# A change to a kernel

A Trainium2 kernel in raw Bass. Each change is traced through the code before it is run; then its result is given, and at the end why.

## The inputs

From the reference program:

~~~python
kernel_name = 'mk_conv_preact_d4_conv_nchw128_4a3cc7'
~~~

The reference program's inputs, by name, type and shape:

~~~text
x: float32 [8, 128, 64, 64]
L0_conv_conv_w: float32 [64, 64, 3, 3]
L0_conv_conv_b: float32 [64]
L0_conv_expand_w: float32 [64, 128]
L0_conv_concat_w: float32 [128, 64]
L0_conv_concat_b: float32 [64]
L0_conv_ln_g: float32 [64]
L0_conv_ln_b: float32 [64]
L0_conv_in_w: float32 [64, 256]
L0_conv_in_b: float32 [256]
L0_conv_conv1d_w: float32 [3, 128]
L0_conv_conv1d_b: float32 [128]
L0_conv_xproj_w: float32 [128, 36]
L0_conv_dt_w: float32 [4, 128]
L0_conv_dt_b: float32 [128]
L0_conv_A_log: float32 [128, 16]
L0_conv_D_ssm: float32 [128]
L0_conv_out_w: float32 [128, 64]
L0_conv_out_b: float32 [64]
L1_conv_w_down: float32 [128, 128, 9]
L1_conv_w_up: float32 [128, 128, 9]
L1_conv_w_right: float32 [128, 128, 9]
L1_conv_w_left: float32 [128, 128, 9]
L2_conv_w1: float32 [128, 128, 5, 1]
L2_conv_w3: float32 [128, 1, 3, 1]
L2_conv_w4: float32 [128, 3, 1, 8]
L3_conv_offset_w: float32 [27, 128, 3, 3]
L3_conv_offset_b: float32 [27]
L3_conv_dcn_w: float32 [128, 128, 3, 3]
L3_conv_dcn_b: float32 [128]
L3_conv_gamma: float32 [128]
L3_conv_beta: float32 [128]
~~~

## The kernel

This version passes the check below. Parts that the changes do not touch are left out, as marked.

~~~python
from contextlib import ExitStack
import concourse.bass as bass
import numpy as np
from concourse import mybir
F32 = mybir.dt.float32
F32R = mybir.dt.float32r
U32 = mybir.dt.uint32
ALU = mybir.AluOpType
ACT = mybir.ActivationFunctionType
AX_X = mybir.AxisListType.X
P = 128
B, H, W = 8, 64, 64
HW = H * W
CH = 512
NCH = HW // CH
ROWS = CH // W
HALF = 64
NS = 16
PADH, PADW = 3, 2
HP, WP = H + 2 * PADH, W + 2 * PADW
TAPS = 9
K1, K3, GT = 5, 3, 3
K7 = K1 + K3 - 1
CREDIT = 32
def after(eng, sem, k, lag=0):
    eng.wait_ge(sem, k + (1 + CREDIT - lag))
# ... lines 27 to 47 left out
def group_norm_scales(nc, ctx_outer, G, summed=False):
    with ExitStack() as ctx:
        tag = G.tag
        mv = ctx.enter_context(nc.sbuf_tensor(f"gn_mv{tag}", [P, B, 2], F32))
        moments = ctx.enter_context(nc.sbuf_tensor(f"gn_moments{tag}", [P, 2, B], F32))
        mean = ctx.enter_context(nc.sbuf_tensor(f"gn_mean{tag}", [P, 2, B], F32))
        var = ctx.enter_context(nc.sbuf_tensor(f"gn_var{tag}", [P, B], F32))
        ps = ctx.enter_context(nc.psum_tensor(f"gn_ps{tag}", [P, 2, B], F32))
        (s_step, s_ps, s_std), done = G.gn_sems, G.gn_done
        S = done * (B + 8)
        G.gn_done += 1
        with nc.Block() as block:
            @block.vector
            def _(dve):
                if summed:
                    for half in (4, 2, 1):
# ... lines 64 to 66 left out
                        nc.vector.tensor_tensor(x[:, :, 0:half], x[:, :, 0:half], x[:, :, half:2 * half], ALU.add).then_inc(s_step, 1)
# ... lines 68 to 70 left out
                else:
# ... lines 72 to 74 left out
                    nc.vector.tensor_copy(moments[:, 0, :], mv[:, :, 0]).then_inc(s_step, 1)
                    nc.vector.tensor_tensor(var[:], mv[:, :, 0], mv[:, :, 0], ALU.mult).then_inc(s_step, 1)
                    dve.wait_ge(s_step, S + B + 2)
                    nc.vector.tensor_tensor(moments[:, 1, :], mv[:, :, 1], var[:], ALU.add).then_inc(s_step, 1)
                dve.wait_ge(s_ps, done + 1)
                nc.vector.tensor_copy(mean[:], ps[:]).then_inc(s_step, 1)
# ... lines 81 to 85 left out
                nc.vector.reciprocal(G.rstd[:], mv[:, :, 0]).then_inc(s_step, 1)
                dve.wait_ge(s_step, S + B + 7)
                nc.vector.scalar_tensor_tensor(G.shift[:], mean[:, 0, :], -1.0, G.rstd[:], ALU.mult, ALU.mult).then_inc(s_step, 1)
                dve.wait_ge(s_step, S + B + 8)
            @block.tensor
            def _(pe):
                pe.wait_ge(s_step, S + B + 3)
                nc.tensor.matmul(ps[:].rearrange("p a b -> p (a b)"), G.group_mean, moments[:].rearrange("p a b -> p (a b)"),
                                 start=True, stop=True).then_inc(s_ps, 1)
            @block.scalar
            def _(act):
                act.wait_ge(s_step, S + B + 6)
# ... lines 98 to 106 stand in the diff
        def sem(name):
            return ctx.enter_context(nc.semaphore(name))
        weights2 = Layer2Weights(nc, G, outer, ctx)
# ... lines 110 to 120 stand in the diff
        s_raw, s_whi, s_wlo = sem("p_raw_landed"), sem("p_w_hi"), sem("p_w_lo")
        s_conv = [sem(f"p_conv{s}") for s in range(NG)]
        s_half = [sem(f"p_half_copied{s}") for s in range(NG)]
        s_sum = [sem(f"p_sum{s}") for s in range(NG)]
        s_new = [sem(f"p_new{s}") for s in range(NG)]
# ... lines 126 to 154 stand in the diff
                clear = G.ring[0:W + 1, HW // (4 * P):, :]
                pool.memset(clear.rearrange("p r e -> p (r e)"), 0.0).then_inc(s_zero, 1)
                weights2.make(pool)
                pool.wait_ge(s_zero, 1)
                flat_clear = clear.rearrange("p r e -> p (r e)")
                second = G.table[1, 0:(W + 1) * (W + 1), :].rearrange("(y x) e -> y (x e)", x=W + 1)
# ... lines 161 to 164 left out
            def _(act):
                def split(d):
                    if d >= 2:
                        for s in range(NG):
                            act.wait_ge(s_conv[s], LINES * (d - 1))
# ... lines 170 to 196 stand in the diff
                                normalise(s, t + 1, 1)
                                copy_half(0, t, s)
                    for s in range(NG):
                        copy_half(0, LINES, s)
                first_sweep()
                for d in range(1, 4):
                    for s in range(NG):
                        act.wait_ge(s_new[s], LINES * d)
                        act.wait_ge(s_lo[s], H * d)
                        round_line(d, 0, s)
                    if d + 1 < 4:
                        split(d + 1)
# ... lines 209 to 214 stand in the diff
                    pe.wait_ge(s_wlo, d + 1)
# ... lines 216 to 229 stand in the diff
            def _(dve):
                def rest_of_line(d, t, s):
                    dve.wait_ge(s_hi[s], t + (1 + H * d))
                    dve.tensor_tensor(lo[s], line(d, s, t), hi[s].bitcast(F32),
                                      ALU.subtract).then_inc(s_lo[s], 1)
                def add_first_x1(t):
                    dve.wait_ge(s_lo[0], t + (1 + H * 3))
                    x = line(3, 0, t)[:, 0, :]
                    dve.tensor_tensor(x, x, first_x1[:, :, t * -1 + (H - 1)], ALU.add).then_inc(s_added, 1)
                for d in range(4):
                    for s in range(NG):
                        rest_of_line(d, 0, s)
                    if d == 3:
                        dve.wait_ge(G.first_x1_landed, 16)
                    with dve.Fori(1, H) as t:
                        for s in range(NG):
# ... lines 246 to 252 stand in the diff
                            dve.scalar_tensor_tensor(line(d, s, t), inflow, 0.0, line(d, s, t), ALU.max,
                                                     ALU.add).then_inc(s_new[s], 1)
                            dve.wait_ge(s_new[s], t + LINES * d)
# ... lines 256 to 258 left out
                for s in range(NG):
                    dve.wait_ge(s_lo[s], 4 * H)
                add_first_x1(H - 1)
                dve.wait_ge(s_added, H)
class Layer2Weights:
    def __init__(self, nc, G, outer, ctx):
        def sb(where, name, shape):
            return where.enter_context(nc.sbuf_tensor(name, shape, F32))
        self.G = G
        G.w7, G.edge, G.w4 = sb(outer, "l2_w7", [P, K7, P]), sb(outer, "l2_edge", [P, 4, P]), sb(outer, "l2_w4", [P, GT, P])
        self.w1, self.w3 = sb(ctx, "l2_w1", [P, K1, P]), sb(ctx, "l2_w3", [P, K3, P])
        self.w4g, self.tmp = sb(ctx, "l2_w4g", [P, GT, 8]), sb(ctx, "l2_tmp", [P, P])
        self.landed = ctx.enter_context(nc.semaphore("c_weights_landed"))
        self.made = ctx.enter_context(nc.semaphore("c_weights_made"))
# ... lines 273 to 301 left out
def load_images_and_weights(nc, G, T, x_dram, clear):
    with ExitStack() as ctx:
        def sb(name, shape, dt=F32):
            return ctx.enter_context(nc.sbuf_tensor(name, shape, dt))
# ... lines 306 to 315 left out
        ps = ctx.enter_context(nc.psum_tensor("w_ps", [P, 8, P], F32))
        s_zero, s_ld, s_mm, s_v, s_hw, s_st = [ctx.enter_context(nc.semaphore(f"w0_{n}"))
                                               for n in ("zero", "landed", "products", "made", "halves_landed", "stats")]
        s_exp = ctx.enter_context(nc.semaphore("w0_exponential"))
        concat_b, ln_g, ln_b, out_b, d_ssm = (cols[:, k:k + 1] for k in range(5))
        c1w = cols[:, 5:8]
        with nc.Block() as block:
            @block.gpsimd
            def _(pool):
# ... lines 325 to 334 left out
            def _(sp):
                sp.dma_start(G.small[:], G.d["small"]).then_inc(s_ld, 16)
                for b in range(4):
                    sp.dma_start(G.X[:, b, :], x_dram[b]).then_inc(G.x_landed[b], 16)
# ... lines 339 to 358 left out
            def _(pe):
# ... lines 360 to 370 left out
            def _(act):
# ... lines 372 to 374 left out
            def _(dve):
# ... lines 376 to 414 left out
        with nc.Block() as block:
            @block.sync
            def _(sp):
# ... lines 418 to 421 left out
def layer0(nc, G, x_dram, x1_dram, c_dram):
# ... lines 423 to 426 left out
    KEEP = G.KEEP
    with ExitStack() as ctx:
        def sb(name, shape, dt=F32):
            return ctx.enter_context(nc.sbuf_tensor(name, shape, dt))
# ... lines 431 to 469 left out
        pf = [ctx.enter_context(nc.psum_tensor(f"m_pf{i}", [P, CH], F32)) for i in range(2)]
# ... lines 471 to 477 left out
        def sem(name):
            q = ctx.enter_context(nc.semaphore("m_" + name))
            credited.append(q)
            return q
        s.p1, s.sq, s.var, s.lnv, s.rstd, s.u = (sem(n) for n in ("p1", "sq", "var", "lnv", "rstd", "u"))
# ... lines 483 to 485 left out
        s.dterm, s.y, s.out, s.fin, s.add = (sem(n) for n in ("dterm", "y", "out", "fin", "add"))
        s.B, s.dA, s.U, s.S, s.HC, s.sum = (sem(n) for n in ("B", "dA", "U", "S", "HC", "sum"))
# ... lines 488 to 508 left out
        def front_pe(g, b, c, what):
# ... lines 510 to 518 left out
            if what in ("tap 0", "tap 1", "tap 2"):
# ... lines 520 to 525 left out
                mm = pe.matmul(pf[0][:], T.scan_in[rows, j, :], un[rows, par, j:j + CH], start=(j == 0), stop=(j == 2))
# ... lines 527 to 539 left out
        def front_act(g, b, c, what):
            act, par = nc.scalar, c % 2
            if what == "norm":
# ... lines 543 to 545 left out
                def tokens(part, first, last):
                    return act.activation(xnc[part, c % 4, first:last], xa[part, par, first:last], ACT.Identity,
                                          bias=G.shift[part, bass.ds(b, 1)], scale=G.rstd[part, bass.ds(b, 1)])
# ... lines 549 to 559 left out
            if what == "pad":
# ... lines 561 to 563 left out
                def rows(part, first, last):
                    return act.activation(xn[part, par, first:last, 1:1 + W], xb[part, par, first:last, :], ACT.Identity,
                                          bias=T.shift_hw[part, bass.ds(b, 1)], scale=T.scale_hw[part, bass.ds(b, 1)])
# ... lines 567 to 651 left out
        def program(eng, at, chunk, front, finish, before=lambda: None):
            def parts(n, one_ahead, two_ahead):
# ... lines 654 to 674 left out
        with nc.Block() as block:
            @block.sync
            def _(sp):
# ... lines 678 to 685 left out
                def x_hw(g, b, c):
                    after(sp, s.xn, g, 2)
                    top, bottom = int(c == 0), int(c == NCH - 1)
                    first, last = c * ROWS - 1 + top, (c + 1) * ROWS + 1 - bottom
# ... lines 690 to 768 left out
            def _(pe):
                def sum_state(g, n):
# ... lines 771 to 773 left out
                    pe.matmul(pY[:], G.ident, hc[:, n % NHC, :], start=False, stop=(n == NS - 1),
                              skip_group_check=True).then_inc(s.sum, 1)
# ... lines 776 to 817 left out
            def _(act):
# ... lines 819 to 862 left out
            def _(pool):
# ... lines 864 to 870 left out
                def result(g):
# ... lines 872 to 874 left out
                    pool.tensor_tensor(res[:, c % 2, :], res[:, c % 2, :], fin[:], ALU.add).then_inc(s.add, 1)
# ... lines 876 to 886 left out
            def _(dve):
# ... lines 888 to 891 left out
                def chunk(g, b, c, prev, parts_ahead):
# ... lines 893 to 899 left out
                    for n in range(NS):
# ... lines 901 to 907 left out
                        dve.tensor_tensor_scan(h[:, n, :], dA[:, n % NDA, :], pB[:, n % NB, :],
                                               T.zero[:, 0:1] if c == 0 else h[:, n, CH - 1:CH],
                                               ALU.mult, ALU.add).then_inc(s.S, 1)
# ... lines 911 to 916 left out
def layers2_and_3(nc, G, x1_dram, x3_dram, out):
    E = W + 1
    NT = CH // P
    NG = TAPS * NT
# ... lines 921 to 924 left out
    GN = 11
    NM = 13
    NO = 3 * TAPS
    QUAD, QUADS = 32, P // 32
    NCLEAR = -(-E * 2 * P // ((RING - HW // (4 * P)) * 4 * P))
    SPAN = 2 * P
    ROUNDS = E * E // SPAN + 1
    TILES = 4
# ... lines 933 to 936 left out
    L_PE, L_ROWS, L_GATE, L_UPDATE = {}, {}, {}, {}
# ... lines 938 to 943 left out
    NORM_AT = max(L_UPDATE)
    T_AT = NORM_AT + 6
    STEPS = ((0, 5), (5, 9), (9, NM))
    T_TABLE = {T_AT + 2 * m: m for m in range(ROUNDS)}
    T_TILE = {at + 1: m for at, m in T_TABLE.items()}
    FIRST_CHUNK_AT = T_AT + 6 + len(STEPS)
    T_PE, T_ROWS, T_OFFS, T_TURN, T_MASK, T_INDEX = {}, {}, {}, {}, {}, {}
    for i in range(NCH):
        at = T_AT + NT * i
        for j in range(TAPS):
            T_PE.setdefault(at + (0, 2, 3)[j // QUADS], []).append((i, j))
        T_ROWS[at - 1] = i
        T_OFFS[at + 4] = i
        T_TURN[at + 5] = i
        T_MASK[at + 6] = i
        for n, steps in enumerate(STEPS):
            T_INDEX[at + 6 + n] = (i, steps)
    ALL = NCH * TAPS
    NORM_STEPS = ((0, (0, 5)), (2, (5, 9)), (3, (9, GN)))
# ... lines 963 to 968 stand in the diff
            return ctx.enter_context(nc.sbuf_tensor(name, shape, dt))
        def sem(name):
            return ctx.enter_context(nc.semaphore(name))
        table = G.table
        base = sb("d_base", [P, 2, NCH, NG])
# ... lines 974 to 979 left out
        with ExitStack() as ctx2:
            def sb2(name, shape, dt=F32):
                return ctx2.enter_context(nc.sbuf_tensor(name, shape, dt))
            def bank(name, shape):
                return ctx2.enter_context(nc.psum_tensor(name, shape, F32))
            xn2 = sb2("l2_xn", [P, 2, ROWS + 2 * PADH, WP])
# ... lines 986 to 989 left out
            mom, gm = sb2("d_moments", [P, 2]), sb2("d_group_moments", [P, 2])
            t3 = sb2("d_gn_tmp", [P, 2])
            norms = sb2("d_norms", [P, 2, 2])
            x1 = gate
            xn = sb2("d_xn", [P, 2, (ROWS + 3) * E + 2])
            om_s = sb2("d_om", [P, CH])
            tT = sb2("d_tT", [P, 2, 4 * P])
            mask = sb2("d_mask", [P, NG])
            V, F, T1 = (sb2(f"d_{n}", [P, 2, NG]) for n in ("V", "F", "T1"))
            I = sb2("d_I", [P, 2, NG], mybir.dt.int32)
            WT = sb2("d_WT", [P, 2, 2, NG])
            J = sb2("d_J", [P, NG])
            tb = sb2("d_table_base", [P, 1])
            IDX = sb2("d_idx", [P, NCH, NG], U32)
            W4 = sb2("d_w4", [P, NCH, NG * 4])
            idx_now = sb2("d_idx_now", [P, 2, NG], U32)
# ... lines 1006 to 1015 stand in the diff
            ps_out = bank("d_ps_out", [P, CH])
            s_offs = sem("d_offsets_out")
            s_omT = sem("d_offsets_turned")
# ... lines 1019 to 1021 left out
            s_math = sem("d_index_steps")
# ... lines 1023 to 1030 left out
            s_gn, s_gm, s_sd = sem("d_gn_steps"), sem("d_gn_moments"), sem("d_gn_deviation")
            s_xn, s_conv, s_mask = sem("d_xn_ready"), sem("d_offsets_summed"), sem("d_mask")
            credited = (s_offs, s_omT, s_tabT, s_tT, s_math, s_mix, s_turn, s_samp, s_dcn, s_out, s_xn2, s_t4, s_gate,
                        s_t3, s_prod, s_x, s_st2, s_add, s_st1, s_gn, s_gm, s_sd, s_xn, s_conv, s_mask)
# ... lines 1035 to 1039 left out
                return samp[:, m % 2, :]
            def table_bank(s, m):
                return ps_b if s.sampling or m % 2 == 0 else ps_s[0]
            s_wnow, s_inow, s_r0, s_st = sem("d_w_now"), sem("d_idx_now"), sem("d_corner0"), sem("d_stats")
# ... lines 1044 to 1053 stand in the diff
                    self.adding = preparing and adding
                    self.q = p + 1
                def ahead(self, at, n):
                    if self.preparing and n in at:
                        return self.q, at[n]
                    if self.sampling and n + ALL in at:
                        return self.p, at[n + ALL]
# ... lines 1061 to 1069 left out
            with nc.Block() as block:
                @block.sync
                def _(sp):
                    def load_x1(q, i):
# ... lines 1074 to 1076 left out
                        sp.dma_start(x1[:], x1_dram[:, bass.ds(CH * gA, CH)]).then_inc(s_x1, 16)
                    for s in credited:
                        sp.sem_inc(s, CREDIT)
                    sp.sem_inc(s_add, NCH)
                    for dst, n in ((base[:].rearrange("p a c k -> p (a c k)"), "base"), (off_w[:], "off_w"),
# ... lines 1082 to 1087 stand in the diff
                        sp.dma_start(table[a, E * E:E * E + 1, :], xn[0:1, 0, 0:2 * P]).then_inc(s_border, 16)
                    sp.wait_ge(s_const, 16 * 7)
                    def image(s):
# ... lines 1091 to 1096 stand in the diff
                                     x3_dram[bass.ds(q, 1)].rearrange("o p f -> p (o f)"),
                                     G.X[:, q, :]).then_inc(s_x3, 16)
                        if s.adding:
# ... lines 1100 to 1105 stand in the diff
                            apart(sp, s_passed)
                            if m < ROUNDS - 1:
                                sp.dma_start(flat[SPAN * m:SPAN * (m + 1), :].rearrange("(p s) e -> p (s e)", s=2),
# ... lines 1109 to 1119 left out
                def _(pool):
# ... lines 1121 to 1148 left out
                def _(act):
                    act.wait_ge(s_zero, 4)
                    def rows(dst, ready, p, c, above, below, side, scale, bias):
# ... lines 1152 to 1156 left out
                        lo = above if top else 0
# ... lines 1158 to 1160 left out
                        act.activation(dst[:, lo:lo + n, side:side + W], XV[:, p, first:first + n, :],
                                       ACT.Identity, bias=bias, scale=scale).then_inc(ready, 1)
# ... lines 1163 to 1167 left out
                    def keep_output(gG):
                        act.wait_ge(s_dcn, TAPS * gG + (TAPS + CREDIT))
                        apart(act, s_passed_act)
                        act.activation(XF[:, bass.ds(CH * gG, CH)], ps_out[:], ACT.Identity,
                                       bias=vecs[:, 0:1]).then_inc(s_out, 1)
                    def sample(s, c, k):
# ... lines 1174 to 1180 left out
                        for t in range(NT):
                            m = NT * k + t
                            r0 = act.activation(R[:, k % 3, t, :], ring[:, m % RING, 0:P], ACT.Copy,
                                                scale=w_now[:, c % 2, 4 * m:4 * m + 1])
# ... lines 1185 to 1191 left out
                    def deviation(q, which):
                        after(act, s_gn, GN * (2 * q + which) + 8)
                        act.activation(t3[:, 1:2], t3[:, 0:1], ACT.Sqrt, bias=G.eps5[:, 0:1]).then_inc(s_sd, 1)
                    def prepare(s, n):
# ... lines 1196 to 1223 left out
                        if s.preparing and n in T_TILE:
                            q, m = s.q, T_TILE[n]
                            after(act, s_tabT, ROUNDS * q + m)
                            before = m - (2 if s.sampling else TILES)
# ... lines 1228 to 1230 left out
                        if s.ahead(T_OFFS, n):
# ... lines 1232 to 1235 left out
                            act.activation(om_s[:], ps_a[:], ACT.Identity, bias=off_b[:, 0:1]).then_inc(s_offs, 1)
                        if s.ahead(T_MASK, n):
# ... lines 1238 to 1240 left out
                            act.wait_ge(s_math, NM * gT + CREDIT)
# ... lines 1242 to 1256 left out
                def _(pe):
                    def contract(gG, k):
                        pe.wait_ge(s_samp, TAPS * gG + (k + 1 + CREDIT))
                        if k == 0:
                            pe.wait_ge(s_out, gG + CREDIT)
                        pe.matmul(ps_out[:], dcn_w[:, k, :], samp[:, k % 3, :], start=(k == 0),
                                  stop=(k == TAPS - 1)).then_inc(s_dcn, 1)
                    def gate_tap(q, i, k):
# ... lines 1265 to 1270 left out
                        mm = pe.matmul(ps_b[:].rearrange("p t (h w) -> p (t h) w", w=W), w4[:, k, :],
                                       xn2[:, i % 2, PADH:PADH + ROWS, 2 * k:2 * k + W], start=(k == 0), stop=(k == GT - 1))
                        if k == GT - 1:
                            mm.then_inc(s_t4, 1)
                    def column_tap(q, i, j):
# ... lines 1276 to 1288 left out
                        mm = pe.matmul(o3, w7[:, j, :], xn2[:, i % 2, j:j + ROWS, PADW:PADW + W],
                                       start=(j == 0), stop=(j == K7 - 1), skip_group_check=True)
                        if j == K7 - 1:
                            mm.then_inc(s_t3, 1)
                    def turn_table(s, q, m):
# ... lines 1294 to 1300 left out
                        for later in range(2):
                            for dy in range(2):
                                first = SPAN * m - E * (ROWS * i - 1) + E * dy + later
                                turned = pe.transpose(table_bank(s, m)[:, 2 * later + dy, :],
                                                      xn[:, i % 2, first:first + each * (P - 1) + 1:each], G.ident)
                        turned.then_inc(s_tabT, 1)
                    def offset_tap(q, i, tap):
# ... lines 1308 to 1314 left out
                        at = E * (1 + ki) + kj
                        quad = tap % QUADS
                        mm = pe.matmul(ps_a[QUAD * quad:QUAD * (quad + 1), :], off_w[:, tap, :],
                                       xn[:, i % 2, at:at + ROWS * E].rearrange("p (h w) -> p h w", w=E)[:, :, 0:W],
                                       start=(tap < QUADS), stop=(tap + QUADS >= TAPS))
                        if tap == TAPS - 1:
                            mm.then_inc(s_conv, 1)
                    def sample(s, c, k):
                        gG = NCH * s.p + c
                        pe.wait_ge(s_samp, TAPS * gG + (k - 3 + 1 + CREDIT))
                        after(pe, s_mix, TAPS * gG + k)
                        for t in range(NT):
                            turned = pe.transpose(ps_s[k % 3][:, t, :], R[:, k % 3, t, :], G.ident)
                        turned.then_inc(s_turn, 1)
                        if k >= BEHIND:
# ... lines 1330 to 1335 stand in the diff
                    def prepare(s, n):
                        if s.preparing:
                            for i, j in L_PE.get(n, ()):
# ... lines 1339 to 1341 left out
                                    column_tap(s.q, i, j - GT)
                            if n == NORM_AT + 1:
                                group_moments(s.q, 1)
# ... lines 1345 to 1350 stand in the diff
                            if n in T_TABLE:
                                turn_table(s, s.q, T_TABLE[n])
                            for i, tap in T_PE.get(n, ()):
                                offset_tap(s.q, i, tap)
                        if s.ahead(T_TURN, n):
                            q, i = s.ahead(T_TURN, n)
# ... lines 1357 to 1368 stand in the diff
                    group_moments(0, 0)
                    def end():
                        for k in range(TAPS - BEHIND, TAPS):
# ... lines 1372 to 1374 left out
                def _(dve):
                    def update(q, i):
# ... lines 1377 to 1383 left out
                        apart(dve, s_passed_dve)
                        x = G.X[:, q, CH * i:CH * (i + 1)]
                        dve.tensor_tensor(x, x, gate[:], ALU.add).then_inc(s_x, 1)
# ... lines 1387 to 1394 stand in the diff
                            apart(dve, s_passed_dve)
                            dve.tensor_tensor(x, x, x1[:], ALU.add).then_inc(s_add, 1)
                        after(dve, s_add, gA)
                        apart(dve, s_passed_dve)
                        dve.bn_stats(SF[:, gA, :], x).then_inc(s_st1, 1)
                    def image_norm(q, which, first, last):
                        step_0, norm = GN * (2 * q + which), norms[:, which, :]
                        def do(step, make, alone=False):
                            if not first <= step < last:
                                return
                            after(dve, s_gn, step_0 + step, 1)
                            if alone:
                                apart(dve, s_passed_dve)
                            make().then_inc(s_gn, 1)
# ... lines 1409 to 1425 left out
                    def next_table(s):
                        dve.wait_ge(s_math, NM * NCH * s.q + CREDIT)
                        dve.tensor_scalar(tb[:], tb[:], -1.0, float(E * E + 1), ALU.mult, ALU.add).then_inc(s_tb, 1)
                        dve.wait_ge(s_tb, s.q)
                        apart(dve, s_passed_dve)
                    def indices(q, i, first, last):
                        gT = NCH * q + i
                        def do(step, make):
                            if not first <= step < last:
                                return
                            dve.wait_ge(s_math, NM * gT + (step + CREDIT))
                            make().then_inc(s_math, 1)
# ... lines 1438 to 1459 left out
                    def next_chunk(p, c):
                        gG = NCH * p + c
                        dve.wait_ge(s_math, NM * gG + (NM + CREDIT))
                        dve.tensor_copy(idx_now[:, c % 2, :], IDX[:, c, :]).then_inc(s_inow, 1)
                        dve.tensor_copy(w_now[:, c % 2, :], W4[:, c, :]).then_inc(s_wnow, 1)
                    def statistics(gG):
                        dve.wait_ge(s_out, gG + (1 + CREDIT))
# ... lines 1467 to 1493 left out
                    def prepare(s, n):
                        if s.preparing:
# ... lines 1496 to 1499 left out
                            for later, steps in NORM_STEPS:
                                if n == NORM_AT + later:
                                    image_norm(s.q, 1, *steps)
                                if s.adding and n == FIRST_NORM_AT + later:
# ... lines 1504 to 1512 left out
                        if not s.sampling and n == FIRST_CHUNK_AT:
                            next_chunk(0, 0)
                    def image(s):
# ... lines 1516 to 1521 stand in the diff
                            dve.sem_inc(s_acc, -NG * NCH)
                    for i in range(NCH):
                        add_x1(0, i)
                    for _, steps in NORM_STEPS:
# ... lines 1526 to 1528 left out
        HB = HW // 2
        mv = sb("b_mv", [P, 2])
        std = sb("b_std", [P, 1])
        scale, shift = sb("b_scale", [P, 1]), sb("b_shift", [P, 1])
# ... lines 1533 to 1537 left out
        with nc.Block() as block:
            @block.vector
            def _(dve):
                dve.bn_aggr(mv[:], G.stats[:].rearrange("p b c s -> p (b c s)")).then_inc(s_step, 1)
                dve.wait_ge(s_std, 1)
                dve.reciprocal(scale[:], std[:]).then_inc(s_step, 1)
                dve.wait_ge(s_step, 2)
                dve.tensor_tensor(scale[:], scale[:], vecs[:, 1:2], ALU.mult).then_inc(s_step, 1)
                dve.wait_ge(s_step, 3)
                dve.tensor_tensor(mv[:, 1:2], mv[:, 0:1], scale[:], ALU.mult).then_inc(s_step, 1)
                dve.wait_ge(s_step, 4)
                dve.tensor_tensor(shift[:], vecs[:, 2:3], mv[:, 1:2], ALU.subtract).then_inc(s_step, 1)
                for n in range(2 * B):
# ... lines 1551 to 1556 left out
                    dve.tensor_tensor(x, x, x3[:, n % 4, :], ALU.add).then_inc(s_sum, 1)
            @block.scalar
            def _(act):
                act.wait_ge(s_step, 1)
                act.activation(std[:], mv[:, 1:2], ACT.Sqrt, bias=G.eps5[:, 0:1]).then_inc(s_std, 1)
                act.wait_ge(s_step, 5)
                for n in range(2 * B):
# ... lines 1564 to 1566 left out
                    act.activation(z[:, n % 2, :], G.X[:, b, h * HB:(h + 1) * HB], ACT.Identity,
                                   bias=shift[:, 0:1], scale=scale[:, 0:1]).then_inc(s_z, 1)
            @block.gpsimd
            def _(pool):
# ... lines 1571 to 1576 left out
            def _(sp):
                for n in range(2 * B):
                    b, h = n // 2, n % 2
                    sp.wait_ge(s_sum, n + 1)
                    sp.dma_start(out[b][:, h * HB:(h + 1) * HB], G.X[:, b, h * HB:(h + 1) * HB]).then_inc(s_stored, 16)
                sp.wait_ge(s_stored, 16 * 2 * B)
def build_program(nc, d, out):
    class G:
        pass
    G.d = d
# ... lines 1587 to 1589 left out
    with ExitStack() as ctx:
        def sb(name, shape, dt=F32):
            return ctx.enter_context(nc.sbuf_tensor(name, shape, dt))
        G.X = sb("X", [P, B, HW])
        G.stats = sb("stats", [P, B, NCH, 6])
        G.sums = sb("sums", [P, B, 2, NCH])
        G.small = sb("small", [P, 4 * P + 32])
        G.ident = G.small[:, 0:P]
        G.group_mean = G.small[:, P:2 * P]
        G.mean64 = G.small[:, 2 * P:3 * P]
        G.centre = G.small[:, 3 * P:4 * P]
        G.pick = G.small[:, 4 * P:4 * P + 32]
        G.eps5 = sb("eps5", [P, 1])
        G.rstd = sb("rstd", [P, B])
        G.shift = sb("shift", [P, B])
        G.gn_sems = [ctx.enter_context(nc.semaphore(n)) for n in ("gn_step", "gn_group_moments", "gn_std")]
        G.gn_done = 0
        G.KEEP, G.NI, G.RING = 2, 4, 12
        G.x_landed = [ctx.enter_context(nc.semaphore(f"x_landed{b}")) for b in range(B)]
        for n, stage in (("L0", lambda: layer0(nc, G, d["x"], x1, c_rows)), ("L1", lambda: layer1(nc, G, ctx, x1)),
                         ("L2", lambda: layers2_and_3(nc, G, x1, x3, out))):
            G.tag = n
            if n == "L1":
                G.ring = sb("d_ring", [P, G.RING, 4 * P])
                G.first_x1_landed = ctx.enter_context(nc.semaphore("first_x1_landed"))
# ... lines 1615 to 1669 left out
~~~

## The check

Each version is built for the chip and then run in the instruction-level simulator with its race detector on. The run must end, and the outputs must be finite and agree with the reference within bounds. A version can fail by a data race, a semaphore race, a deadlock, NaN or inf, wrong values, a read of memory that it has not written, or a refusal by the build. The simulator fills memory that was never written with NaN and refuses most reads of bytes that still belong to an earlier tile.

## Change 1, to the kernel above

~~~diff
--- before.py
+++ after.py
@@ -98,9 +98,11 @@
                 nc.scalar.activation(mv[:, :, 0], mean[:, 1, :], ACT.Sqrt, bias=G.eps5[:, 0:1]).then_inc(s_std, 1)
 def layer1(nc, G, outer, x1_dram):
     NG, NI, LINES = 2, G.NI, H - 1
+    FIRST, COUNT = (0, NI), (NI, B - 1 - NI)
     HALFWAY = H // 2
     MID = TAPS // 2
     INSIDE = [(k, max(0, MID - k), W - max(0, k - MID)) for k in (MID, *range(MID), *range(MID + 1, TAPS))]
+    PAD, REACH = (0, MID), (INSIDE, [(k, 0, W) for k, _, _ in INSIDE])
     with ExitStack() as ctx:
         def sb(name, shape, dt=F32):
             return ctx.enter_context(nc.sbuf_tensor(name, shape, dt))
@@ -110,11 +112,10 @@
         raw = sb("prop_raw", [P, TAPS * P])
         w_hi = sb("prop_w_hi", [P, 2, TAPS * P], F32R)
         w_lo = sb("prop_w_lo", [P, 2, TAPS * P], F32R)
-        parts = [sb(f"prop_parts{s}", [P, 2, W, NI], F32R) for s in range(NG)]
-        hi = [t[:, 0, :, :].rearrange("p w i -> p i w") for t in parts]
-        lo = [t[:, 1, :, :].rearrange("p w i -> p i w") for t in parts]
-        ps = [ctx.enter_context(nc.psum_tensor(f"prop_ps{s}", [P, 2, W, NI], F32)) for s in range(NG)]
-        sums = [sb(f"prop_sum{s}", [P, W, NI]) for s in range(NG)]
+        parts = [sb(f"prop_parts{s}", [P, 2, W + 2 * PAD[s], COUNT[s]], F32R) for s in range(NG)]
+        hi, lo = ([t[:, h, PAD[s]:PAD[s] + W, :].rearrange("p w i -> p i w") for s, t in enumerate(parts)] for h in range(2))
+        ps = [ctx.enter_context(nc.psum_tensor(f"prop_ps{s}", [P, 2, W, COUNT[s]], F32)) for s in range(NG)]
+        sums = [sb(f"prop_sum{s}", [P, W, COUNT[s]]) for s in range(NG)]
         s_zero = sem("p_zero")
         s_late = sem("p_second_halves_landed")
         s_norm = [sem(f"p_S_normed{s}") for s in range(NG)]
@@ -126,29 +127,32 @@
         s_hi = [sem(f"p_hi{s}") for s in range(NG)]
         s_lo = [sem(f"p_lo{s}") for s in range(NG)]
         s_added = sem("p_first_x1_added")
+        s_last, s_pad = sem("p_last_image_normed"), sem("p_pads_zeroed")
         XV = G.X[:].rearrange("p b (h w) -> p b h w", h=H)
         first_x1 = G.ring[:, 0:HW // (4 * P), :].rearrange("p r e -> p (r e)").rearrange("p (h w) -> p h w", h=H)
         names = ["w_down", "w_up", "w_right", "w_left"]
         def line(d, s, t):
             idx = t if d % 2 == 0 else t * -1 + (H - 1)
             if d < 2:
-                return XV[:, NI * s:NI * s + NI, idx, :]
-            return XV[:, NI * s:NI * s + NI, :, idx]
+                return XV[:, FIRST[s]:FIRST[s] + COUNT[s], idx, :]
+            return XV[:, FIRST[s]:FIRST[s] + COUNT[s], :, idx]
         with nc.Block() as block:
             @block.sync
             def _(sp):
                 sp.dma_start(raw[:], G.d[names[0]]).then_inc(s_raw, 16)
-                for b in range(NI, B):
+                for b in range(NI, B - 1):
                     sp.dma_start(G.X[:, b, 0:HALFWAY * W], x1_dram[:, b * HW:b * HW + HALFWAY * W]).then_inc(G.x_landed[b], 16)
-                for b in range(G.KEEP, B):
+                for b in range(G.KEEP, B - 1):
                     sp.dma_start(G.X[:, b, HALFWAY * W:HW], x1_dram[:, b * HW + HALFWAY * W:(b + 1) * HW]).then_inc(s_late, 16)
                 weights2.load(sp)
+                sp.dma_start(G.X[:, B - 1, :], x1_dram[:, (B - 1) * HW:B * HW]).then_inc(G.x_landed[B - 1], 16)
                 sp.dma_start(first_x1[:].rearrange("p h w -> p (h w)"), x1_dram[:, 0:HW]).then_inc(G.first_x1_landed, 16)
                 for d in range(1, 4):
                     sp.wait_ge(s_wlo, d)
                     sp.dma_start(raw[:], G.d[names[d]]).then_inc(s_raw, 16)
             @block.gpsimd
             def _(pool):
+                pool.memset(parts[1][:].bitcast(F32).rearrange("p a w i -> p (a w i)"), 0.0).then_inc(s_pad, 1)
                 for d in range(4):
                     pool.wait_ge(s_whi, d + 1)
                     pool.tensor_tensor(w_lo[:, d % 2, :], raw[:], w_hi[:, d % 2, :].bitcast(F32), ALU.subtract).then_inc(s_wlo, 1)
@@ -170,27 +174,29 @@
                     act.wait_ge(s_raw, 16 * (d + 1))
                     act.activation(w_hi[:, d % 2, :], raw[:], ACT.Copy).then_inc(s_whi, 1)
                 def round_line(d, t, s):
+                    if d == 0 and s == 1:
+                        act.wait_ge(s_pad, 1)
                     act.activation(hi[s], line(d, s, t), ACT.Copy).then_inc(s_hi[s], 1)
                 def copy_half(d, t, s):
                     act.wait_ge(s_conv[s], t + LINES * d)
                     act.activation(sums[s][:], ps[s][:, 1, :, :], ACT.Copy).then_inc(s_half[s], 1)
                 def normalise(s, first, n):
-                    for b in range(NI * s, NI * s + NI):
+                    for b in range(FIRST[s], FIRST[s] + COUNT[s]):
                         x = XV[:, b, bass.ds(first, n), :].rearrange("p h w -> p (h w)")
                         act.activation(x, x, ACT.Identity, bias=G.shift[:, b:b + 1],
                                        scale=G.rstd[:, b:b + 1]).then_inc(s_norm[s], 1)
                 def first_sweep():
                     for s in range(NG):
-                        for b in range(NI * s, NI * s + NI):
+                        for b in range(FIRST[s], FIRST[s] + COUNT[s]):
                             act.wait_ge(G.x_landed[b], 32)
                         normalise(s, 0, 2)
-                        act.wait_ge(s_norm[s], NI)
+                        act.wait_ge(s_norm[s], COUNT[s])
                         round_line(0, 0, s)
                         if s == 0:
                             split(0)
                     for first, last in ((1, HALFWAY - 1), (HALFWAY - 1, LINES)):
                         if first > 1:
-                            act.wait_ge(s_late, 16 * (B - G.KEEP))
+                            act.wait_ge(s_late, 16 * (B - 1 - G.KEEP))
                             split(1)
                         with act.Fori(first, last) as t:
                             for s in range(NG):
@@ -209,6 +215,11 @@
                     with act.Fori(1, H) as t:
                         for s in range(NG):
                             copy_half(d, t, s)
+                act.wait_ge(G.x_landed[B - 1], 32)
+                last = G.X[:, B - 1, :]
+                act.activation(last, last, ACT.Identity, bias=G.shift[:, B - 1:B],
+                               scale=G.rstd[:, B - 1:B]).then_inc(s_last, 1)
+                act.wait_ge(s_last, 1)
             @block.tensor
             def _(pe):
                 for d in range(4):
@@ -216,14 +227,16 @@
                     with pe.Fori(1, H) as t:
                         for s in range(NG):
                             pe.wait_ge(s_hi[s], t + H * d)
-                            for k, a, b in INSIDE:
+                            for k, a, b in REACH[s]:
+                                first = PAD[s] + a + k - MID
                                 pe.matmul(ps[s][:, 1, a:b, :], w_lo[:, d % 2, k * P:(k + 1) * P],
-                                          parts[s][:, 0, a + k - MID:b + k - MID, :],
+                                          parts[s][:, 0, first:first + b - a, :],
                                           start=(k == MID), stop=False, skip_group_check=True)
                             pe.wait_ge(s_lo[s], t + H * d)
-                            for k, a, b in INSIDE:
+                            for k, a, b in REACH[s]:
+                                first = PAD[s] + a + k - MID
                                 mm = pe.matmul(ps[s][:, :, a:b, :], w_hi[:, d % 2, k * P:(k + 1) * P],
-                                               parts[s][:, :, a + k - MID:b + k - MID, :],
+                                               parts[s][:, :, first:first + b - a, :],
                                                start=False, stop=(k == TAPS - 1), skip_group_check=True)
                             mm.then_inc(s_conv[s], 1)
             @block.vector
@@ -246,7 +259,7 @@
                             dve.wait_ge(s_half[s], t + LINES * d)
                             dve.tensor_tensor(sums[s][:], ps[s][:, 0, :, :], sums[s][:], ALU.add).then_inc(s_sum[s], 1)
                             if d == 0:
-                                dve.wait_ge(s_norm[s], t * NI)
+                                dve.wait_ge(s_norm[s], t * COUNT[s])
                             dve.wait_ge(s_sum[s], t + LINES * d)
                             inflow = sums[s][:].rearrange("p w i -> p i w")
                             dve.scalar_tensor_tensor(hi[s], inflow, 0.0, line(d, s, t), ALU.max, ALU.add).then_inc(s_hi[s], 1)
@@ -963,6 +976,28 @@
     ADD_AT = {T_AT + NT * i: i for i in range(NCH)}
     X1_LOAD = {max(0, NT * i - 4) // 2: i for i in range(1, NCH)}
     FIRST_NORM_AT = max(T_MASK)
+    LINES, MID = H - 1, TAPS // 2
+    INSIDE = [(k, max(0, MID - k), W - max(0, k - MID)) for k in (MID, *range(MID), *range(MID + 1, TAPS))]
+    LINE_AT, LINES_BEFORE, WEIGHTS_AT = {}, {}, {}
+    d, t, free, before = 0, 1, 0, -1
+    for p in range(B - 2):
+        for n in range(ALL):
+            LINES_BEFORE[p, n] = LINES * d + t - 1
+            at = ALL * p + n
+            if d == 4 or at < free or n in T_TURN or n == FIRST_NORM_AT + 1 or (n <= NORM_AT and n % 2):
+                continue
+            since = [k for k in range(before + 1, at + 1)]
+            turned = [k for k in since if k % ALL in T_MASK]
+            LINE_AT[p, n] = (d, t, NCH * (turned[-1] // ALL + 1) + T_MASK[turned[-1] % ALL] if turned else None,
+                             p + 2 if any(k == ALL * p + FIRST_NORM_AT + 2 for k in since) else None)
+            before, t = at, t + 1
+            if t > LINES:
+                d, t = d + 1, 1
+                m = max(0, (n + 1 - T_AT) // 2 + 1)
+                if d < 4:
+                    WEIGHTS_AT[(p, m) if m < ROUNDS else (p + 1, -1)] = d
+                free = max(at, ALL * p + NORM_AT + 1 if m == 0 else 0) + 4
+    assert d == 4 and before < ALL * (B - 3) + T_AT
     assert max(ADD_AT) < FIRST_NORM_AT and max(FIRST_NORM_AT + 3, max(T_TABLE) + 3, max(T_INDEX)) < ALL
     with ExitStack() as ctx:
         def sb(name, shape, dt=F32):
@@ -1006,10 +1041,12 @@
             w_now = sb2("d_w_now", [P, 2, NG * 4])
             R = sb2("d_mix", [P, 3, NT, P])
             samp = sb2("d_samp", [P, 3, CH])
+            w_line = sb2("p_w_line", [P, TAPS * P])
             ps_a = bank("l_ps_a", [P, CH])
             ps_b = bank("l_ps_b", [P, NT, P])
             ps_c = bank("l_ps_c", [P, CH])
             ps_moments = (ps_c[:, 0:2], ps_a[:, 0:2])
+            ps_line = ps_c[:, CH // 2:CH // 2 + W]
             ps_om = ps_c[:, 0:NT * NO].rearrange("p (t o) -> p t o", o=NO)
             acc = bank("d_acc", [P, NT, P])
             ps_s = [bank(f"d_ps_s{i}", [P, NT, P]) for i in range(3)]
@@ -1044,10 +1081,14 @@
             s_passed, s_passed_dve, s_passed_act = (sem(f"d_waits_passed{n}") for n in ("", "_dve", "_act"))
             s_land = [sem(f"d_tap_landed{i}") for i in range(DEEP)]
             s_tb = sem("d_table_base_set")
+            s_wline, s_line_conv, s_line = sem("p_line_weights_landed"), sem("p_line_summed"), sem("p_line_updated")
             XV = G.X[:].rearrange("p b (h w) -> p b h w", h=H)
             XF = G.X[:].rearrange("p b f -> p (b f)")
             SF = G.stats[:].rearrange("p b c s -> p (b c) s")
             SI = G.stats[:].rearrange("p b c s -> p b (c s)")
+            def line(d, t):
+                idx = t if d % 2 == 0 else H - 1 - t
+                return XV[:, B - 1, idx, :] if d < 2 else XV[:, B - 1, :, idx]
             class Pass:
                 def __init__(self, p, sampling=True, preparing=True, first=False, adding=True):
                     self.p, self.sampling, self.preparing, self.first = p, sampling, preparing, first
@@ -1082,6 +1123,11 @@
                                    (off_b[:], "off_b"), (dcn_w[:], "dcn_w"), (vecs[:, 0:1], "dcn_b"),
                                    (vecs[:, 1:2], "gamma"), (vecs[:, 2:3], "beta")):
                         sp.dma_start(dst, G.d[n]).then_inc(s_const, 16)
+                    line_weights = ["w_down", "w_up", "w_right", "w_left"]
+                    sp.dma_start(w_line[:], G.d[line_weights[0]]).then_inc(s_wline, 16)
+                    def load_line_weights(d):
+                        sp.wait_ge(s_line_conv, LINES * d)
+                        sp.dma_start(w_line[:], G.d[line_weights[d]]).then_inc(s_wline, 16)
                     sp.wait_ge(s_zero, 4)
                     sp.wait_ge(G.table_cleared, 16 * NCLEAR)
                     for a in range(2):
@@ -1091,6 +1137,8 @@
                         if not s.preparing:
                             return
                         q = s.q
+                        if (s.p, -1) in WEIGHTS_AT:
+                            load_line_weights(WEIGHTS_AT[s.p, -1])
                         after(sp, s_x, NCH * q + (NCH - 1))
                         apart(sp, s_passed)
                         sp.dma_start(x3_dram[q] if isinstance(q, int) else
@@ -1100,6 +1148,8 @@
                             load_x1(q + 1, 0)
                         flat = table[q % 2]
                         for m in range(ROUNDS):
+                            if (s.p, m) in WEIGHTS_AT:
+                                load_line_weights(WEIGHTS_AT[s.p, m])
                             if s.adding and m in X1_LOAD:
                                 load_x1(q + 1, X1_LOAD[m])
                             after(sp, s_tT, ROUNDS * q + m)
@@ -1330,6 +1380,23 @@
                             contract(gG, k - BEHIND)
                         elif not (s.first and c == 0):
                             contract(gG - 1, k - BEHIND + TAPS)
+                    def sum_line(d, t, turned, moments):
+                        if t == 1:
+                            pe.wait_ge(s_wline, 16 * (d + 1))
+                        if LINES * d + t > 1:
+                            pe.wait_ge(s_line, LINES * d + t - 1)
+                        if turned is not None:
+                            pe.wait_ge(s_math, NM * turned + (1 + CREDIT))
+                        if moments is not None:
+                            after(pe, s_gn, GN * 2 * moments + 5)
+                        x = line(d, t - 1)
+                        for k, a, b in INSIDE:
+                            mm = pe.matmul(ps_line[:, a:b], w_line[:, k * P:(k + 1) * P], x[:, a + k - MID:b + k - MID],
+                                           start=(k == MID), stop=(k == TAPS - 1), skip_group_check=True)
+                        mm.then_inc(s_line_conv, 1)
+                    def lines_read(p, n):
+                        if LINES_BEFORE.get((p, n), 0):
+                            pe.wait_ge(s_line, LINES_BEFORE[p, n])
                     def group_moments(q, which):
                         after(pe, s_gn, GN * (2 * q + which) + 4)
                         pe.matmul(ps_moments[which], G.group_mean, mom[:], start=True, stop=True).then_inc(s_gm, 1)
@@ -1345,6 +1412,7 @@
                             if s.adding and n == FIRST_NORM_AT + 1:
                                 after(pe, s_mask, NCH * s.q + (NCH - 1))
                                 pe.wait_ge(s_math, NM * NCH * s.q + (NM * (NCH - 1) + 1 + CREDIT))
+                                lines_read(s.p, n)
                                 group_moments(s.q + 1, 0)
                             if n == T_AT and not s.sampling:
                                 pe.wait_ge(s_const, 16 * 7)
@@ -1357,12 +1425,15 @@
                             gT = NCH * q + i
                             after(pe, s_offs, gT)
                             pe.wait_ge(s_math, NM * gT + CREDIT)
+                            lines_read(s.p, n)
                             for t in range(NT):
                                 turned = pe.matmul(ps_om[:, t, :], om_s[:, t * P:(t + 1) * P], off_w[:, TAPS, 0:NO],
                                                    start=True, stop=True)
                             turned.then_inc(s_omT, 1)
                     def image(s):
                         for n in range(ALL):
+                            if (s.p, n) in LINE_AT:
+                                sum_line(*LINE_AT[s.p, n])
                             if s.sampling:
                                 sample(s, n // TAPS, n % TAPS)
                             prepare(s, n)
@@ -1387,8 +1458,14 @@
                         after(dve, s_x, gL)
                         apart(dve, s_passed_dve)
                         dve.bn_stats(SF[:, gL, :], x).then_inc(s_st2, 1)
+                    def update_line(d, t, *_):
+                        dve.wait_ge(s_line_conv, LINES * d + t)
+                        x = line(d, t)
+                        dve.scalar_tensor_tensor(x, ps_line, 0.0, x, ALU.max, ALU.add).then_inc(s_line, 1)
                     def add_x1(q, i):
                         gA = NCH * q + i
+                        if q == B - 1:
+                            dve.wait_ge(s_line, 4 * LINES)
                         x = XF[:, bass.ds(CH * gA, CH)]
                         if not (isinstance(q, int) and q == 0):
                             dve.wait_ge(s_x1, 16 * gA + (16 - 16 * NCH))
@@ -1516,6 +1593,10 @@
                         for n in range(ALL):
                             if s.sampling:
                                 sample(s, n // TAPS, n % TAPS)
+                            if (s.p, n - 1) in LINE_AT:
+                                update_line(*LINE_AT[s.p, n - 1])
+                            elif n == 0 and (s.p - 1, ALL - 1) in LINE_AT:
+                                update_line(*LINE_AT[s.p - 1, ALL - 1])
                             prepare(s, n)
                         if s.sampling:
                             dve.wait_ge(s_acc, NG * NCH)
~~~

### Trace

1. Hunks in order.
 - layer1 constants: `FIRST`, `COUNT` give groups of 4 and 3 images; `PAD`, `REACH` are added.
 - Buffers `parts`, `hi`, `lo`, `ps`, `sums` are resized; `parts[1]` is `[P,2,72,3]`, `ps[1]` is `[P,2,64,3]`.
 - `s_last`, `s_pad` are new; sync loads images 4..6, then image 7 whole; Pool clears `parts[1]`.
 - ACT: pad wait, counts by `COUNT[s]`, late wait `16 * (B - 1 - G.KEEP)`, image 7 normalised at the end.
 - PE: `REACH[s]` and shifted starts. DVE: `t * COUNT[s]`.
 - layers2_and_3: tables `LINE_AT`, `LINES_BEFORE`, `WEIGHTS_AT`; `w_line`; `ps_line` in `ps_c`; three semaphores; `line`.
 - sync: `load_line_weights`. PE: `sum_line`, `lines_read`. DVE: `update_line`, a wait in `add_x1`, a call in `image`.

2. Load counts. Image 7 formerly received two layer-1 loads, `x_landed[7]` for the first half and `s_late` for the second. Now one DMA gives `x_landed[7]` its 16, so the wait for 32 covers the whole image. `s_late` gets images 2..6, five DMAs, 80, and `16 * (8 - 1 - 2)` is 80. Closed.

3. Norm counts. `normalise(1, 0, 2)` adds 3 and covers lines 0 and 1. Trip t adds 3 more for line t+1. DVE at t=1 needs 3, at t=30 needs 90, at t=63 needs 189; line t is normalised when the count is 3t. For s=0 the factor is 4, as before. Closed.

4. Pads. Who writes columns 0..3 and 68..71 of `parts[1]`? `pool.memset(parts[1][:].bitcast(F32)...)`. ACT waits `s_pad` before the first `hi[1]`; DVE writes `lo[1]` only after `s_hi[1]`; PE reads after `s_hi[1]`. All three are behind the memset, and no later write reaches the pads. For k=0, `first` is 0 and the read covers 0..63; for k=8 it covers 8..71, inside 72. Zero has the same bits in both dtypes. Group 0 keeps `PAD` 0 and the old ranges.

5. PSUM of layer 1. `ps[1]` uses 384 columns, 1536 bytes; its first matmul is k=MID with start over half 1. Half 0 then has clear bits, so the first full matmul overwrites it, and later taps add, as the Trainium skill's page on PSUM states for `first_mm`. The full reach adds products with zero pads, the same sum as clipping. Does a three-image row leave an odd moving count? The count is 64*3=192 or 384, always even.

6. Image 7 handover. ACT waits `x_landed[7]` at 32, normalises in place and waits `s_last`. The Block ends before layers2_and_3, where PE reads row 0. Closed.

7. Line recurrence. For d=0, t=1, PE reads row 0 without an `s_line` wait. For t=2 it waits 1. For d=1, t=1 it waits 63; the last line, d=3, t=63, waits 251. DVE waits `s_line_conv` at 63d+t, then writes `line(d, t)`. DVE rereading cells that it wrote in an earlier sweep is ordered too: PE's increment follows PE's wait on those `s_line` values. Reversed lines use `H - 1 - t`, matching layer 1. The op is max with 0, then add, the same as layer 1.

8. Could adjacent lines deadlock? PE at step n+1 waits for the line summed at n; DVE updates it at n+1 after `sample(n+1)`. PE's own sample n+1 waits `s_mix` for k, so the DVE mix precedes PE's part. The printed PE waits show mixing ahead of transposition; the body of DVE's `sample` is left out. At n=0 DVE uses the key `(s.p - 1, ALL - 1)`, so a line at step 71 is not lost.

9. Bank `ps_c` also holds `ps_om` (columns 0..107) and moments 0; `ps_line` is columns 256..319. Before turning, `lines_read` waits for every issued line, and no line is placed on a `T_TURN` step, so DVE has left the bank before PE writes it. Before a line, `turned` gives `NM * turned + 1`: chunk i of pass p maps to `NCH * (p+1) + i`, the `gT` of that turn. DVE's first index step is then done. Moments of pass p belong to image p+2, and step 5 of `GN * 2 * (p+2)` is waited.

10. Does ACT's mask read also share that bank? `group_moments` waits both `s_mask` and `s_math`, but `sum_line` waits only `s_math`. ACT's mask has `act.wait_ge(s_math, NM * gT + CREDIT)`, so it does not wait for DVE's step 0. If both read `ps_om`, the skill's PSUM page makes even read against read on one bank and quadrant a collision, so DVE's step would have to follow `s_mask`, and `s_math` + 1 would imply it. The deciding lines in `indices` and the mask branch are left out. This remains the main B risk.

11. `column_tap` writes `o3`, whose bank is not printed. Were it `ps_c`, lines at even n up to `NORM_AT` would overlap it. Unseen, so no finding rests on it.

12. Weights. d=0 loads at once. For d, sync waits `s_line_conv` at 63d, so PE has finished reading `w_line`; PE waits `s_wline` at 16(d+1). Can sync block PE's table rounds? If the sweep ends at n, m is (n+1-T_AT)//2+1, and round m is turned after n. Round m-1 is turned by n+1 and tiled by n+2, while the next line is not before n+4. For m=0 the bound is `NORM_AT + 1` plus 4, after the last update. For m=17 or more the load moves to the next pass. No cycle.

13. Completion. The assert puts the last line before `ALL * 5 + T_AT`; pass 5 adds x1 to image 7 from T_AT, and `add_x1` waits 252. ACT and PE prepare image 7 later. This needs `s.p` to be a Python int: dictionary keys and `q == B - 1` demand it. `isinstance(q, int)` hints at register passes, but the lines that make passes are left out. The printed code does not settle it.

14. Space. `w_line` adds 1152*4 = 4608 bytes; the whole total cannot be formed, since several allocations are left out. PSUM gains no bank. The `scalar_tensor_tensor` of `update_line` has one PSUM input and one SBUF input, which is legal for VectorE.

15. Weighing. No printed line gives a certain fault. The riskiest new access is PE writing `ps_line` beside readers of `ps_om`; it is closed by `pe.wait_ge(s_math, NM * turned + (1 + CREDIT))` provided the mask read comes before that step. Behind it stand the pass index type and the 4608 bytes. The forecast is a pass, with a bank conflict as the main alternative.

Verdict before the run: it passes the check (chance of passing: 66 in 100).

### Result

The version failed with a data race.

~~~text
PsumBankConflict: PSUM bank conflict (core 0): DVE READ(l_ps_c) and the earlier PE WRITE(l_ps_c) both use PSUM bank 2, partitions 0-31, and nothing orders them: the earlier instruction is PE instruction #12371 and engine DVE is only synchronized with PE instructions through #12362.
Prior Instruction I-41890 :  PE Matmult out=[dt.float32@l_ps_c_set+256:[[512, 128], [1, 60]]] in=[dt.float32@X_set+28676:[[32768, 128], [1, 60]], dt.float32@p_w_line_set+1024:[[1152, 128], [1, 128]]] start_tensor_calc=False stop_tensor_calc=True tile_size=(128, 128) tile_position=(0, 0)  update:S[p_line_summed]++1
Current Instruction I-52035 : DVE TensorCopy wait:S[d_gn_steps]>=59 out=[dt.float32@d_group_moments_set:[[2, 128], [1, 2]]] in=[dt.float32@l_ps_c_set:[[512, 128], [1, 2]]]  update:S[d_gn_steps]++1
~~~

## Trying a fix

The message pairs a DVE read of `l_ps_c` columns 0 and 1 with a PE write at column 256. DVE's `d_gn_steps` >= 59 is 32 of credit plus 27, that is `GN * 2 * 1 + 5`: the first norm of image 1, copying its group moments. The PE matmul reads `X_set+28676`, row 0 of image 7 from column 4, with tap 8: the last tap of the line d=0, t=1. Image 1's moments are written in the pass before pass 0, but `before = -1` starts `since` at pass 0, and `any(k == ALL * p + FIRST_NORM_AT + 2 ...)` looks only inside the current pass. The first line therefore gets `moments` None, and PE enters the bank before step 5. A repair must give it moments image 1, hence a wait for 60. The table is the place: the same test would also miss any later gap that crosses a pass boundary.

~~~diff
--- before.py
+++ after.py
@@ -980,5 +980,5 @@
     INSIDE = [(k, max(0, MID - k), W - max(0, k - MID)) for k in (MID, *range(MID), *range(MID + 1, TAPS))]
     LINE_AT, LINES_BEFORE, WEIGHTS_AT = {}, {}, {}
-    d, t, free, before = 0, 1, 0, -1
+    d, t, free, before = 0, 1, 0, -ALL - 1
     for p in range(B - 2):
         for n in range(ALL):
@@ -989,6 +989,7 @@
             since = [k for k in range(before + 1, at + 1)]
             turned = [k for k in since if k % ALL in T_MASK]
+            normed = [k for k in since if k % ALL == FIRST_NORM_AT + 2]
             LINE_AT[p, n] = (d, t, NCH * (turned[-1] // ALL + 1) + T_MASK[turned[-1] % ALL] if turned else None,
-                             p + 2 if any(k == ALL * p + FIRST_NORM_AT + 2 for k in since) else None)
+                             normed[-1] // ALL + 2 if normed else None)
             before, t = at, t + 1
             if t > LINES:
~~~

For the first line `since` now covers the preceding pass; floor division gives -1 there, so `moments` is 1 and PE waits `s_gn` at 22 + 5 + 33 = 60, the value after DVE's copy. The added `turned` wait names chunk 7 of image 0, which `group_moments` already awaited. DVE reaches both in the earlier pass, so no cycle is seen. Risks remain in left-out bodies: other users of bank 2, the order of `sample` on DVE, and later lines hidden by this first stop. Chance of passing: 80 in 100.

The patched version passed the check.

The pass confirms that the first line's missing wait on image 1's moments was the fault, and that no second one hid behind it in the check; the patched version was not run on a chip. The patch cures the fault. It gives up the first line's overlap with that copy, and its added `turned` wait asks nothing new of PE. That "any later gap" across a pass boundary would be missed is too wide: only one with `FIRST_NORM_AT + 2` in its earlier pass. No run tested such a gap alone.

## Why change 1 failed

The Trainium skill's page on PSUM decides the case: a TensorE write and a VectorE read of one bank and quadrant must be ordered, even on different columns. Before the change there were no line matmuls in `ps_c` that could follow `group_moments` into the bank.

On a chip (not run) an overlap would raise `PSUM_COLLISION` and mostly return wrong moments. Columns 0 and 1 keep their data if the two accesses miss each other.

The trace in hindsight. Step 9 went wrong. It says "Moments of pass p belong to image p+2, and step 5 of `GN * 2 * (p+2)` is waited", but never ran the table for its first entry. It assumed that every line that needed the wait had it, although `self.q = p + 1` shows a preparing pass before p=0.

The same step's claim about `turned` is also false for the first line of the failing version, where it is `None`. For PE that gap was harmless: `group_moments` had already waited for `s_mask` and `s_math` of the last chunk.

Step 15 named that `s_math` wait as closing the riskiest access, yet the first line does not execute it. The read that failed is of the moments in `ps_c`, and step 15 names only readers of `ps_om`. Step 10's mask question and step 13's question about the pass index concern lines that the repair leaves alone. The patched version has them unchanged and no failure appeared there.

To carry over. When waits come from a table built over a schedule, compute its first entry by hand and ask which reads of the shared PSUM bank were left pending by a prologue pass outside the table's range.
